# A change to a kernel

A Trainium2 kernel in raw Bass for eight cores. Each change is traced through the code before it is run; then its result is given, and at the end why.

## The inputs

From the reference program:

~~~python
kernel_name = 'mk_seq_postln_d1_jaxref_4096_a33fb0'
def setup_inputs(seed: int = 0):
    np.random.seed(seed)
    _w = jnp.asarray
    def _L0_attn_setup():
        import jax, jax.numpy as jnp
        import numpy as np
        BH = 32
        BW = 32
        key = jax.random.key(seed)
        k1, k2, k3, k4 = jax.random.split(key, 4)
        B, S, K, N = (2, 2048, 4096, 4096)
        data = jax.random.normal(k1, (B, S, K), dtype=jnp.float32)
        weight = jax.random.normal(k2, (N, K), dtype=jnp.float32) * 0.02
        bias = jax.random.normal(k3, (N,), dtype=jnp.float32) * 0.02
        Nb, Kb = (N // BH, K // BW)
        block_on = jax.random.uniform(k4, (Nb, Kb)) < 0.3
        mask = jnp.repeat(jnp.repeat(block_on, BH, axis=0), BW, axis=1).astype(jnp.int32)
        return {'data': data, 'mask': mask, 'weight': weight, 'bias': bias}
    _L0_attn_in = _L0_attn_setup()
    def _L0_ffn_setup():
        import jax, jax.numpy as jnp
        import numpy as np
        E = 8
        R = 16
        TOP_K = 2
        SCALING = 32.0 / 16.0
        D_IN = 4096
        D_OUT = 4096
        key = jax.random.key(seed)
        ks = jax.random.split(key, 6)
        x = jax.random.normal(ks[0], (4, 2048, D_IN), jnp.float32)
        Wb = jax.random.normal(ks[1], (D_OUT, D_IN), jnp.float32) * 0.02
        bias = jax.random.normal(ks[2], (D_OUT,), jnp.float32) * 0.02
        Wr = jax.random.normal(ks[3], (E, D_IN), jnp.float32) * 0.01
        A = jax.random.normal(ks[4], (E, R, D_IN), jnp.float32) * (1.0 / np.sqrt(D_IN))
        Bm = jax.random.normal(ks[5], (E, D_OUT, R), jnp.float32) * 0.01
        return {'x': x, 'Wb': Wb, 'bias': bias, 'Wr': Wr, 'A': A, 'Bm': Bm}
    _L0_ffn_in = _L0_ffn_setup()
    _d = {
        "L0_attn_data": _L0_attn_in["data"],
        "L0_attn_mask": _L0_attn_in["mask"],
        "L0_attn_weight": _L0_attn_in["weight"],
        "L0_attn_bias": _L0_attn_in["bias"],
        "L0_ffn_Wb": _L0_ffn_in["Wb"],
        "L0_ffn_bias": _L0_ffn_in["bias"],
        "L0_ffn_Wr": _L0_ffn_in["Wr"],
        "L0_ffn_A": _L0_ffn_in["A"],
        "L0_ffn_Bm": _L0_ffn_in["Bm"],
    }
    _x0 = _d["L0_attn_data"]
    _d["L0_attn_data"] = jax.random.normal(jax.random.fold_in(jax.random.key(seed), 1), (4, 4096, 4096), dtype=_x0.dtype)
    del _x0
    return _d
~~~

## The kernel

This version passes the check below. Parts that the changes do not touch are left out, as marked.

~~~python
import contextlib
import numpy as np
import ml_dtypes
import concourse.bass as bass
import concourse.mybir as mybir
from concourse.bass_utils import run_bass_kernel_spmd
F32 = mybir.dt.float32
BF16 = mybir.dt.bfloat16
I32 = mybir.dt.int32
AX = mybir.AxisListType.X
ALU = mybir.AluOpType
AF = mybir.ActivationFunctionType
BF = ml_dtypes.bfloat16
D = 4096
KT = D // 128
T = 2048
TW = 512
NTC = T // TW
E = 8
R = 16
ER = E * R
EPS = 1e-5
NCORES = 8
NW = 4
WT = KT + 1
NB = 4
NST = 4
NXR = 4
NSQ = 2
NO = 4
GRP = 4
DIR = 4
def make_units():
    u = [(0, n, tc) for tc in range(4) for n in range(GRP)]
    u += [(0, n, tc) for n in range(GRP, KT - GRP) for tc in range(4)]
    u += [(0, n, tc) for tc in (0, 1) for n in range(KT - GRP, KT)]
    u += [(0, n, tc) for n in range(KT - GRP, KT) for tc in (2, 3)]
    u += [(1, n, tc) for tc in (0, 1) for n in range(GRP)]
    u += [(1, n, tc) for n in range(GRP, KT) for tc in (0, 1)]
    u += [(2, n, tc) for n in range(KT - DIR) for tc in (2, 3)]
    return u
UNITS = make_units()
NO_OF = {u: i + 1 for i, u in enumerate(UNITS)}
L1_UNITS = 128
STATS_AT = (117, 126, 137, 148, 195, 212)
STATS_KT = {126: 8, 212: 28}
SUM_AT = {4 * n - 4: n for n in range(GRP, KT - GRP)}
SUM_AT.update({107: KT - 4, 109: KT - 3, 111: KT - 2, 113: KT - 1})
CLEAR_AT = {4 * n - 2: n for n in range(GRP + 1, KT - GRP)}
CLEAR_AT[12] = GRP
CLEAR_AT.update({108: KT - 4, 110: KT - 3, 112: KT - 2, 114: KT - 1})
LOW_RANK_AT = {165: 2, 172: 3}
NORM_AT = {}
# ... lines 54 to 59 left out
    NORM_AT.setdefault((126, 126, 126, 127, 127, 128, 128)[_p], []
                       ).append((1, _p))
for _p in range(11, 16):
    NORM_AT.setdefault((129, 129, 129, 130, 130)[_p - 11], []).append((1, _p))
POOL_SUMS = [i for i in range(117, 137) if i not in (129, 133)]
L2A_END = 192
NUNITS = len(UNITS)
BLOCKS = 8
GROUPS = 8 * BLOCKS
TURNS = 7
NPS = 8
P2 = 2 * (KT - DIR)
def tile_no(ph, n):
    return ph * KT + n
FIFTH = GRP
EXTRA = 3 * KT - DIR - 1
QT = 4
QW = KT // QT
SLOT, PREV, LOADS = {}, {}, {}
for _i in range(3 * KT):
    if _i in (FIFTH, EXTRA):
        SLOT[_i] = NW + (_i == FIFTH)
    elif _i >= 3 * KT - DIR:
        SLOT[_i] = _i - (3 * KT - DIR)
    else:
        SLOT[_i] = (_i - (_i > FIFTH)) % NW
    _same = [_j for _j in range(_i) if SLOT[_j] == SLOT[_i]]
    PREV[_i] = _same[-1] if _same else None
    LOADS[_i] = len([_j for _j in _same if _j > FIFTH]) + 1
def masked(n, part=QT - 1):
    return QT * n + part + 1 if n <= FIFTH else QT * (FIFTH + 1) + n - FIFTH
LAST_OF_TILE = {}
for _i, (_ph, _n, _tc) in enumerate(UNITS):
    LAST_OF_TILE[tile_no(_ph, _n)] = _i + 1
def build_program():
    nc = bass.Bass("TRN2", target_bir_lowering=False,
                   dynamic_dma_scratch_size=8192)
    def dram_in(name, shape, dt=F32):
        return nc.dram_tensor(name, shape, dt, kind="ExternalInput").ap()
    xk = dram_in("xk", [NTC, 8, 128, 4 * TW])
    mask = dram_in("mask", [KT, 128, 4096], I32)
    w0 = dram_in("w0", [KT, 128, KT * 128])
# ... lines 102 to 107 left out
    out = nc.dram_tensor("out", [2, KT, 128, TW], F32,
                         kind="ExternalOutput").ap()
    outt = nc.dram_tensor("outt", [BLOCKS, 128, D], F32, kind="ExternalOutput").ap()
    rdr = nc.dram_tensor("rdr", [NTC, KT, 128, TW], BF16, kind="Internal").ap()
    udr = nc.dram_tensor("udr", [2, KT, 128, TW], BF16, kind="Internal").ap()
# ... lines 113 to 119 left out
    with contextlib.ExitStack() as st:
        sem = lambda name: st.enter_context(nc.semaphore(name))
        sbuf = lambda name, shape, dt: st.enter_context(
            nc.sbuf_tensor(name, shape, dt))
        psum = lambda name: st.enter_context(
            nc.psum_tensor(name, [128, 512], F32))
        X = sbuf("X", [128, NTC * KT * TW], BF16)
        wall = sbuf("wt", [128, NW * WT * 128], BF16)
        wt = [wall[:, i * WT * 128:(i + 1) * WT * 128] for i in range(NW)]
        wtok = wall[:, :].rearrange("p (i c) -> p i c", c=WT * 128)
        ovA = sbuf("ovA", [128, 4096], BF16)
        ovB = sbuf("ovB", [128, 4096], BF16)
        mstg = [ovA[:, i * 2048:(i + 1) * 2048] for i in range(2)]
        at = ovA[:, :]
        ostg = [ovA[:, i * 1024:(i + 1) * 1024].bitcast(F32) for i in range(NO)]
        xres = [ovB[:, i * TW:(i + 1) * TW] for i in range(NXR)]
        g_t = ovB[:, 0:2048]
        wx = ovB[:, 2048:2560]
        wnx = ovB[:, 2560:3072]
        lorax = ovB[:, 3072:3200]
        tail = X[:, BLOCKS * (KT - DIR) * 128:2 * KT * TW]
        pstg = [tail[:, i * TW:(i + 1) * TW] for i in range(NPS)]
        stg = [sbuf(f"stg{i}", [128, TW], BF16) for i in range(NST)]
        S1 = sbuf("S1", [128, T], F32)
        S2 = sbuf("S2", [128, T], F32)
        sq = [sbuf(f"sq{i}", [128, TW], F32) for i in range(NSQ)]
        ln = sbuf("ln", [128, 4 * TW], F32)
        tmp = ln[:, 0:2 * TW]
        rstd = ln[:, 2 * TW:3 * TW]
        nmr = ln[:, 3 * TW:4 * TW]
        wfifth = ln[:, :].bitcast(BF16)
        lgT = sbuf("lgT", [128, TW], F32)
        ident = sbuf("ident", [128, 128], BF16)
        onesf = sbuf("onesf", [128, 128], F32)
        sel = sbuf("sel", [128, E], F32)
        bat = sbuf("bat", [128, KT], F32)
# ... lines 156 to 165 left out
        wv = sbuf("wv", [128, 4 * E], F32)
        smr = sbuf("smr", [128, 4], F32)
        rsr = sbuf("rsr", [128, 4], F32)
        wn = sbuf("wn", [128, 4 * E], BF16)
        mt = sbuf("mt", [128, 8], F32)
        vt = sbuf("vt", [128, 8], F32)
        rt = sbuf("rt", [128, 8], F32)
        nmt = sbuf("nmt", [128, 8], F32)
        ex = sbuf("ex", [128, 8], F32)
        rs = sbuf("rs", [128, 8], F32)
        rq = sbuf("rq", [128, 8], F32)
        tsum = sbuf("tsum", [128, 16], F32)
        biasl = tmp[:, 0:TW]
        yb = [tmp[:, TW:2 * TW], lgT[:, :]]
        pm = [psum(f"pm{i}") for i in range(NB)]
        ph_ = psum("ph")
        plog = psum("plog")
        pstA = psum("pstA")
        pstB = psum("pstB")
        HEAD = NTC * GRP
        side = [ph_, plog, pstA, pstB]
        def bank_of(i):
            if i < HEAD and (i // GRP) % 2:
                return side[i % NB]
            return pm[i % NB]
        def bank_user(i):
            return max(0, i - 7) if i < HEAD + NB else i - NB + 1
        def xt(tc, kt):
            o = (tc * KT + kt) * TW
            return X[:, o:o + TW]
        def wblk(i, kt):
            if i == EXTRA:
                return lorax if kt == KT else ovA[:, kt * 128:(kt + 1) * 128]
            if i == FIFTH:
                return wfifth[:, kt * 128:(kt + 1) * 128]
            return wt[SLOT[i]][:, kt * 128:(kt + 1) * 128]
        NOT_ = 12
        sums4 = [S[:, j * TW:(j + 1) * TW] for S in (S1, S2) for j in (0, 1)]
        def fstage(g):
            r = g % NOT_
            if r < 4:
                return tail[:, 2 * r * TW:2 * (r + 1) * TW].bitcast(F32)
            if r < 8:
                return ostg[r - 4]
            return sums4[r - 8]
        def xpiece(tc, p):
            o = (tc * KT + 4 * p) * TW
            return X[:, o:o + 4 * TW]
# ... lines 214 to 230 left out
        s_evict = sem("s_evict")
        s_s1 = sem("s_s1")
        s_sq = sem("s_sq")
        s_s2 = sem("s_s2")
        s_st = sem("s_st")
        s_msq = sem("s_msq")
        s_var = sem("s_var")
# ... lines 238 to 246 left out
        s_wn = sem("s_wn")
        s_wexp = sem("s_wexp")
        s_wx = sem("s_wx")
        s_g = sem("s_g")
        s_fin = sem("s_fin")
        s_tp = [sem(f"s_tp{i}") for i in range(NPS)]
        s_fa = sem("s_fa")
        s_fv = sem("s_fv")
        s_nmt = sem("s_nmt")
        s_ot = [sem(f"s_ot{i}") for i in range(NOT_)]
        s_bl = sem("s_bl")
        s_bq = sem("s_bq")
        s_ts = sem("s_ts")
        s_v = sem("s_v")
        block = st.enter_context(nc.Block())
        WB = (KT - DIR) * 128
        def ytok(b, n, tiles):
            o = b * WB + n * 128
            return X[:, o:o + tiles * 128]
        def p2_slot(i):
            k = i - (NUNITS - P2)
            return pstg[k % NPS]
        def acc(b):
            return pm[b % 2]
        @block.gpsimd
        def _(g):
            def load_mask(n):
                for h in range(2):
                    k = 2 * n + h
                    if k >= 2:
                        g.wait_ge(s_mred, k - 1)
                    g.dma_start(mstg[h], mask[n, :, h * 2048:(h + 1) * 2048]
                                ).then_inc(s_mask[h], 16)
            def load_w(ph, n):
                i = tile_no(ph, n)
                if i == EXTRA:
# ... lines 283 to 286 left out
                    g.dma_start(lorax, wb[n, :, KT * 128:WT * 128]
                                ).then_inc(s_w[NW], 16)
                    return
                if PREV[i] is not None:
                    g.wait_ge(s_unit, LAST_OF_TILE[PREV[i]])
                if ph == 0:
                    g.dma_start(wt[SLOT[i]][:, 0:KT * 128], w0[n, :, :]
                                ).then_inc(s_w[SLOT[i]], 16)
                else:
                    g.dma_start(wt[SLOT[i]][:, :], wb[n, :, :]
                                ).then_inc(s_w[SLOT[i]], 16)
            def load_parts(n):
                dst = wfifth if n == FIFTH else wt[SLOT[n]]
                for k in range(QT):
                    c = slice(k * QW * 128, (k + 1) * QW * 128)
                    g.dma_start(dst[:, c], w0[n, :, c]).then_inc(s_wq[n][k], 16)
            def load_x(tc, p):
                g.dma_start(xpiece(tc, p), xk[tc, p, :, :]
                            ).then_inc(s_x[tc][p], 16)
# ... lines 306 to 330 left out
            g.dma_start(wrt[:, 0:KT * E], wr).then_inc(s_wr, 16)
            def sums(no):
                ph, n, tc = UNITS[no - 1]
                sl = slice(tc * TW, (tc + 1) * TW)
                g.wait_ge(s_evict, no)
                g.wait_ge(s_s1, no - 1)
                g.tensor_tensor(S1[:, sl], S1[:, sl],
                                stg[(no - 1) % NST][:, :], ALU.add
                                ).then_inc(s_s1, 1)
                g.wait_ge(s_sq, no)
                g.wait_ge(s_s2, no - 1)
                g.tensor_tensor(S2[:, sl], S2[:, sl],
                                sq[(no - 1) % NSQ][:, :], ALU.add
                                ).then_inc(s_s2, 1)
            done = 0
            for no in POOL_SUMS:
# ... lines 347 to 350 left out
            for i in range(done, 2 * KT - DIR):
                load_w(1 + i // KT, i % KT)
            g.wait_ge(s_x1, NTC * 16)
            g.dma_start(biasl, bl).then_inc(s_bl, 16)
            for i in sorted(range(3 * KT - DIR, 3 * KT), key=PREV.get):
                load_w(2, i - 2 * KT)
        @block.sync
        def _(sy):
# ... lines 359 to 361 left out
            sy.dma_start(ident[:, :], identc).then_inc(s_const[2], 16)
            sy.dma_start(onesf[:, :], onesc).then_inc(s_const[3], 16)
            sy.dma_start(sel[:, :], selc).then_inc(s_const[4], 16)
            def reload(tc):
                sy.wait_ge(s_evict, NO_OF[(0, KT - 1, tc)])
                for p in range(8):
                    for kt in range(4 * p, 4 * p + 4):
                        i = NO_OF[(0, kt, tc)] - 1
                        sy.wait_ge(s_spill[i % NST], 16 * (i // NST + 1))
                    sy.dma_start(
                        xpiece(tc, p).rearrange("p (k t) -> p k t", t=TW),
                        rdr[tc, 4 * p:4 * p + 4, :, :].transpose([1, 0, 2])
                    ).then_inc(s_r[tc % 2][p], 16)
# ... lines 375 to 393 left out
            def fetch(k):
                i = NO_OF[(1, k % KT, k // KT)] - 1
                sy.wait_ge(s_spill[i % NST], 16 * (i // NST + 1))
                if k >= NST:
                    sy.wait_ge(s_fin, k - NST + 1)
                else:
                    sy.wait_ge(s_spill[k % NST], 16 * (L2A_END // NST))
                    sy.wait_ge(s_s1, L2A_END)
                    sy.wait_ge(s_sq, L2A_END)
                sy.dma_start(stg[k % NST][:, :], udr[k // KT, k % KT, :, :]
                             ).then_inc(s_urel[k % NST], 16)
            def store(j):
                sy.wait_ge(s_fin, j + 1)
                sy.dma_start(out[j // KT, j % KT, :, :], ostg[j % NO]
                             ).then_inc(s_out[j % NO], 16)
# ... lines 409 to 411 left out
            for i in range(NUNITS - P2, NUNITS):
                _ph, n, tc = UNITS[i]
                sy.wait_ge(s_evict, i + 1)
                for j in range(4):
                    sy.dma_start_transpose(
                        ytok(4 * (tc - 2) + j, n, 1),
                        p2_slot(i)[:, j * 128:(j + 1) * 128]
                    ).then_inc(s_tp[(i - (NUNITS - P2)) % NPS], 16)
                if 196 <= i + 1 <= 211 or 213 <= i + 1 <= 228:
                    for j in (fin, fin + 1):
# ... lines 422 to 432 left out
            for r in range(NOT_):
                sy.wait_ge(s_ot[r], 16 * len(range(r, GROUPS, NOT_)))
        @block.tensor
        def _(t):
            def stats(k, tc):
                last = NO_OF[(0 if k < 4 else 1 if tc < 2 else 2, KT - 1, tc)]
                t.wait_ge(s_s1, last)
                t.wait_ge(s_s2, last)
                if k == 0:
                    t.wait_ge(s_const[3], 16)
# ... lines 443 to 448 left out
                t.matmul(pstB[:, :], onesf[:, :], S2[:, tc * TW:(tc + 1) * TW],
                         start=True, stop=True).then_inc(s_st, 1)
            def low_rank(tc):
                if tc == 0:
                    t.wait_ge(s_at, 16)
                    t.wait_ge(s_wr, 16)
                else:
                    t.wait_ge(s_g, tc)
                for kt in range(KT):
                    if kt % 2 == 0:
                        t.wait_ge(s_x1, tc * 16 + kt // 2 + 1)
                    mm = t.matmul(ph_[:, :], at[:, kt * ER:(kt + 1) * ER],
                                  xt(tc, kt), start=(kt == 0),
                                  stop=(kt == KT - 1))
                mm.then_inc(s_h, 1)
                for kt in range(KT):
                    j = kt % 4
                    mm = t.matmul(plog[32 * j:32 * j + 32, :],
                                  wrt[:, kt * E:kt * E + 32], xt(tc, kt),
                                  start=(kt < 4), stop=(kt >= KT - 4))
                mm.then_inc(s_lg, 1)
            def by_token(tc):
                if tc == 0:
                    t.wait_ge(s_const[4], 16)
                t.wait_ge(s_lgc, tc + 1)
                for b in range(4):
                    mm = t.matmul(plog[:, b * E:(b + 1) * E],
                                  lgT[:, b * 128:(b + 1) * 128], sel[:, :],
                                  start=True, stop=True)
                mm.then_inc(s_tok, 1)
            def expand(tc):
                if tc == 0:
                    t.wait_ge(s_const[2], 16)
                t.wait_ge(s_wn, tc + 1)
                for b in range(4):
                    mm = t.matmul(plog[:, b * 128:(b + 1) * 128],
                                  wnx[:, b * ER:(b + 1) * ER], ident[:, :],
                                  start=True, stop=True)
                mm.then_inc(s_wexp, 1)
            def lora(i):
                ph, n, tc = UNITS[i]
                t.matmul(pm[i % NB][:, :], wblk(tile_no(ph, n), KT),
                         g_t[:, tc * TW:(tc + 1) * TW],
                         start=False, stop=True).then_inc(s_unit, 1)
            def token_sums():
                t.wait_ge(s_s1, NUNITS)
                t.wait_ge(s_s2, NUNITS)
                for b in range(BLOCKS):
                    o = 2 * TW + b * 128
                    t.matmul(plog[:, b:b + 1], S1[:, o:o + 128], onesf[:, 0:1],
                             start=True, stop=True)
                    mm = t.matmul(plog[:, 8 + b:9 + b], S2[:, o:o + 128],
                                  onesf[:, 0:1], start=True, stop=True)
                mm.then_inc(s_st, 1)
            for tc in range(NTC):
                steps = [((0, 1, 2, 3), range(8))]
                if tc == 0:
                    steps = [((0, 1), range(3)), ((2,), range(3)),
                             ((3,), range(3)), ((0, 1, 2, 3), range(3, 8))]
                for tiles, pieces in steps:
                    for p in pieces:
                        if 0 in tiles:
                            t.wait_ge(s_x[tc][p], 16)
                        for n in tiles:
                            i = tc * GRP + n
                            if tc == 0:
                                t.wait_ge(s_wm, masked(n, 4 * p // QW))
                            if p == 0 and bank_user(i):
                                t.wait_ge(s_evict, bank_user(i))
                            for kt in range(4 * p, 4 * p + 4):
                                mm = t.matmul(
                                    bank_of(i)[:, :],
                                    wt[n][:, kt * 128:(kt + 1) * 128],
                                    xt(tc, kt), start=(kt == 0),
                                    stop=(kt == KT - 1))
                            if p == 7:
                                mm.then_inc(s_unit, 1)
            routed = None
            for i, (ph, n, tc) in enumerate(UNITS):
                if i < HEAD:
                    continue
                if ph == 1 and n == 0:
                    low_rank(tc)
                    routed = (tc, i)
# ... lines 533 to 543 left out
                for kt in range(KT):
# ... lines 545 to 549 left out
                    if routed and i == routed[1] and kt == 16:
                        by_token(routed[0])
                    if routed and i == routed[1] + 1 and kt == 8:
                        expand(routed[0])
                    if i + 1 in STATS_AT and kt == STATS_KT.get(i + 1, 16):
                        k = STATS_AT.index(i + 1)
                        stats(k, k % 4)
                if ph == 0:
                    mm.then_inc(s_unit, 1)
                elif ph == 1 and n == 0:
                    pass
                elif ph == 1 and n == 1 and routed[1] == i - 1:
                    t.wait_ge(s_g, tc + 1)
                    lora(i - 1)
                    lora(i)
                else:
                    if (ph, n) == (2, 0):
                        t.wait_ge(s_g, tc + 1)
                    lora(i)
            for j in range(3 * KT - DIR, 3 * KT):
                t.wait_ge(s_w[SLOT[j]], 16 * LOADS[j])
            for b in range(BLOCKS):
                tc, o = 2 + b // 4, (b % 4) * 128
                t.wait_ge(s_evict, NUNITS - NB + 1 + b if b < 2
                          else NUNITS + b - 1)
                for kt in range(KT):
                    t.matmul(acc(b)[:, :], xt(tc, kt)[:, o:o + 128],
                             wtok[:, :, kt * 128:(kt + 1) * 128],
                             start=(kt == 0), stop=False)
                    if b == 0 and kt == 16:
                        token_sums()
                for j in range(DIR):
                    t.matmul(acc(b)[:, j * 128:(j + 1) * 128],
                             xt(tc, KT - DIR + j)[:, o:o + 128], ident[:, :],
                             start=False, stop=False)
                t.matmul(acc(b)[:, :], g_t[:, tc * TW + o:tc * TW + o + 128],
                         wtok[:, :, KT * 128:WT * 128],
                         start=False, stop=True).then_inc(s_unit, 1)
        @block.vector
        def _(v):
            vn = [0]
            def step(inst):
                inst.then_inc(s_v, 1)
                vn[0] += 1
                v.wait_ge(s_v, vn[0])
            def sum_mask(n):
                for h in range(2):
                    v.wait_ge(s_mask[h], 16 * (n + 1))
                    v.tensor_reduce(
                        bs[:, 2 * h:2 * h + 2].unsqueeze(2),
                        mstg[h].rearrange("p (b e) -> p b e", e=1024),
                        AX, ALU.add).then_inc(s_mred, 1)
                v.wait_ge(s_mred, 2 * n + 2)
                step(v.tensor_scalar(q[n % 2][:, :], bs[:, :], 0.0, None,
                                     ALU.is_gt))
            def clear_weights(n):
                tile = wfifth if n == FIFTH else wt[SLOT[n]]
                parts = QT if n <= FIFTH else 1
                for k in range(parts):
                    if n <= FIFTH:
                        v.wait_ge(s_wq[n][k], 16)
                    else:
                        v.wait_ge(s_w[SLOT[n]], 16 * LOADS[n])
                    size = KT * 128 // parts
                    w = tile[:, k * size:(k + 1) * size].rearrange(
                        "p (k m) -> p k m", m=128)
                    for b in range(4):
                        wsl = w[:, :, b * 32:(b + 1) * 32]
                        mm = v.tensor_scalar(wsl, wsl, q[n % 2][:, b:b + 1],
                                             None, ALU.mult)
                        if b < 3:
                            mm.then_inc(s_v, 1)
                            vn[0] += 1
                        else:
                            v.wait_ge(s_v, vn[0])
                            mm.then_inc(s_wm, 1)
            def evict(i):
                ph, n, tc = UNITS[i]
                bank = bank_of(i)[:, :]
                sqr = sq[i % NSQ][:, :]
                v.wait_ge(s_unit, i + 1)
                if ph == 2:
                    k = i - (NUNITS - P2)
                    dst = p2_slot(i)
                    if k >= NPS:
                        v.wait_ge(s_sq, i - NPS + 1)
                        v.wait_ge(s_tp[k % NPS], 64 * (k // NPS))
                else:
                    dst = stg[i % NST][:, :]
                    if i >= NST:
                        v.wait_ge(s_s1, i - NST + 1)
                        v.wait_ge(s_sq, i - NST + 1)
                        v.wait_ge(s_spill[i % NST], 16 * (i // NST))
                if ph == 0:
                    v.wait_ge(s_xres[i % NXR], 64 * (i // NXR + 1))
                    v.scalar_tensor_tensor(
                        dst, bank, bat[:, n:n + 1], xres[i % NXR],
                        ALU.add, ALU.add).then_inc(s_evict, 1)
                else:
                    v.scalar_tensor_tensor(
                        dst, bank, bft[:, n:n + 1], xt(tc, n),
                        ALU.add, ALU.add).then_inc(s_evict, 1)
                sl = slice(tc * TW, (tc + 1) * TW)
                if i + 1 in POOL_SUMS:
                    return
                v.wait_ge(s_evict, i + 1)
                v.wait_ge(s_s1, i)
                if n == 0:
                    v.tensor_copy(S1[:, sl], dst).then_inc(s_s1, 1)
                else:
                    v.tensor_tensor(S1[:, sl], S1[:, sl], dst,
                                    ALU.add).then_inc(s_s1, 1)
                v.wait_ge(s_sq, i + 1)
                v.wait_ge(s_s2, i)
                if n == 0:
                    v.tensor_copy(S2[:, sl], sqr).then_inc(s_s2, 1)
                else:
                    v.tensor_tensor(S2[:, sl], S2[:, sl], sqr,
                                    ALU.add).then_inc(s_s2, 1)
            def moments(k):
                v.wait_ge(s_msq, k + 1)
                step(v.scalar_tensor_tensor(rstd[:, :], pstB[:, :], 1.0 / D,
                                            nmr[:, :], ALU.mult,
                                            ALU.subtract))
                v.tensor_scalar(rstd[:, :], rstd[:, :], 0.0, EPS,
                                ALU.max, ALU.add).then_inc(s_var, 1)
                v.wait_ge(s_rstd, k + 1)
                step(v.scalar_tensor_tensor(pstA[:, :], pstA[:, :], 1.0 / D,
                                            rstd[:, :], ALU.mult, ALU.mult))
            def normalise(tc, p):
                if p % 2 == 0:
# ... lines 681 to 692 left out
            def copy_logits(tc):
                v.wait_ge(s_lg, tc + 1)
                if tc:
                    v.wait_ge(s_tok, tc)
                v.tensor_copy(lgT[:, :], plog[:, :]).then_inc(s_lgc, 1)
            def route(tc):
                v.wait_ge(s_tok, tc + 1)
# ... lines 700 to 715 left out
                v.wait_ge(s_exp, tc + 1)
                step(v.tensor_tensor(wv[:, :], exr[:, :], msk[:, :], ALU.mult))
                step(v.reduce_sum(smr[:, :].unsqueeze(2), wv3, axis=AX))
                step(v.reciprocal(rsr[:, :], smr[:, :]))
                step(v.scalar_tensor_tensor(
                    wn[:, :].rearrange("p (b e) -> p b e", e=E), wv3, 2.0,
                    wide(rsr), ALU.mult, ALU.mult))
                if tc:
                    v.wait_ge(s_wexp, tc)
# ... lines 725 to 728 left out
            def weigh(tc):
                v.wait_ge(s_wx, tc + 1)
                v.wait_ge(s_h, tc + 1)
                v.tensor_tensor(g_t[:, tc * TW:(tc + 1) * TW], ph_[:, :], wx,
                                ALU.mult).then_inc(s_g, 1)
            def final(j):
                v.wait_ge(s_urel[j % NST], 16 * (j // NST + 1))
                src = stg[j % NST][:, :]
                dst = ostg[j % NO]
                if j == 0:
                    v.wait_ge(s_h, 4)
                if j >= NO:
                    v.wait_ge(s_out[j % NO], 16 * (j // NO))
                step(v.tensor_tensor(dst, src, pstB[:, :], ALU.mult))
                v.tensor_tensor(dst, dst, pstA[:, :],
                                ALU.subtract).then_inc(s_fin, 1)
            def block_evict(b):
                no = NUNITS + 1 + b
                v.wait_ge(s_unit, no)
                if b == 0:
                    v.wait_ge(s_bl, 16)
                v.scalar_tensor_tensor(yb[b % 2], acc(b)[:, :], 1.0, biasl,
                                       ALU.mult, ALU.add,
                                       accum_out=rs[:, b:b + 1]
                                       ).then_inc(s_evict, 1)
                v.wait_ge(s_evict, no)
            def block_moments(b):
                c = slice(b, b + 1)
                step(v.tensor_scalar(nmt[:, c], rs[:, c], -1.0 / D, tsum[:, c],
                                     ALU.mult, ALU.add))
                step(v.scalar_tensor_tensor(ex[:, c], nmt[:, c], nmt[:, c],
                                            tsum[:, 8 + b:9 + b], ALU.mult,
                                            ALU.subtract))
                v.wait_ge(s_bq, b + 1)
                v.tensor_scalar(vt[:, c], rq[:, c], ex[:, c], EPS,
                                ALU.subtract, ALU.max).then_inc(s_var, 1)
            def finish(g):
                b = g // 8
                v.wait_ge(s_rstd, 7 + b)
                if g >= NOT_:
                    v.wait_ge(s_ot[g % NOT_], 16 * (g // NOT_))
                src = ytok(b, 4 * (g % 8), 4) if g % 8 < TURNS else yb[b % 2]
                v.tensor_scalar(fstage(g), src, nmt[:, b:b + 1],
                                rt[:, b:b + 1], ALU.add, ALU.mult
                                ).then_inc(s_fv, 1)
            v.memset(wrt[:, KT * E:KT * E + 24], 0.0).then_inc(s_zero, 1)
            fin = 0
            for i, (ph, n, tc) in enumerate(UNITS):
                no = i + 1
                if i == 0:
                    for j in range(GRP):
# ... lines 780 to 782 left out
                    v.wait_ge(s_const[1], 16)
                if ph == 1 and n == 0 and tc == 0:
                    normalise(1, 7)
                    copy_logits(0)
# ... lines 787 to 790 left out
                    normalise(1, 10)
                if ph == 1 and n == 0 and tc == 1:
                    copy_logits(1)
                    route(1)
                    weigh(1)
                if i in LOW_RANK_AT:
                    copy_logits(LOW_RANK_AT[i])
                    route(LOW_RANK_AT[i])
                    weigh(LOW_RANK_AT[i])
                if no in STATS_AT:
                    moments(STATS_AT.index(no))
                evict(i)
                if no in SUM_AT:
                    sum_mask(SUM_AT[no])
                if no in CLEAR_AT:
                    clear_weights(CLEAR_AT[no])
                for q_ in NORM_AT.get(no, ()):
                    normalise(*q_)
                if 196 <= no <= 211 or 213 <= no <= 228:
                    final(fin)
                    final(fin + 1)
                    fin += 2
            v.wait_ge(s_st, 7)
            v.tensor_scalar(tsum[:, 0:8], plog[:, 0:8], -1.0 / D, None, ALU.mult
                            ).then_inc(s_ts, 1)
            v.tensor_scalar(tsum[:, 8:16], plog[:, 8:16], 1.0 / D, EPS,
                            ALU.mult, ALU.add).then_inc(s_ts, 1)
            v.wait_ge(s_ts, 2)
            for r in range(NPS):
                v.wait_ge(s_tp[r], 64 * len(range(r, P2, NPS)))
            for b in range(BLOCKS):
                block_evict(b)
                block_moments(b)
                for q_ in range(1, 8, 2):
                    finish(8 * b + q_)
        @block.scalar
        def _(sc):
            from concourse.hw_specs import get_activation_tables
            for idx, (nm, funcs) in enumerate(
                    get_activation_tables(nc.m.arch).items()):
                if nm == "natural_log_exp_and_others":
                    sc.add_instruction(mybir.InstLoadActFuncSet(
                        name=nc.get_next_instruction_name(),
                        act_func_set_id=idx, ins=[], outs=[]))
                    break
            def deviation(k):
                sc.wait_ge(s_st, k + 1)
                sc.activation(nmr[:, :], pstA[:, :], AF.Square, scale=1.0 / D
                              ).then_inc(s_msq, 1)
                sc.wait_ge(s_var, k + 1)
                sc.activation(nmr[:, :], rstd[:, :], AF.Ln).then_inc(s_ln, 1)
                sc.wait_ge(s_ln, k + 1)
                sc.activation(pstB[:, :], nmr[:, :], AF.Exp, scale=-0.5)
                sc.activation(rstd[:, :], nmr[:, :], AF.Exp, scale=-0.5
                              ).then_inc(s_rstd, 1)
            def block_deviation(b):
                c = slice(b, b + 1)
                sc.wait_ge(s_evict, NUNITS + 1 + b)
                if b == 0:
                    sc.wait_ge(s_s2, NUNITS)
                sc.activation(sq[0][:, :], yb[b % 2], AF.Square,
                              scale=D ** -0.5, accum_out=rq[:, c]
                              ).then_inc(s_bq, 1)
                sc.wait_ge(s_var, 7 + b)
                sc.activation(rt[:, c], vt[:, c], AF.Ln).then_inc(s_ln, 1)
                sc.wait_ge(s_ln, 7 + b)
                sc.activation(rt[:, c], rt[:, c], AF.Exp, scale=-0.5
                              ).then_inc(s_rstd, 1)
                sc.wait_ge(s_rstd, 7 + b)
                sc.activation(mt[:, c], nmt[:, c], AF.Identity,
                              scale=rt[:, c]).then_inc(s_nmt, 1)
            def finish(g):
                b = g // 8
                sc.wait_ge(s_nmt, b + 1)
                if g >= NOT_:
                    sc.wait_ge(s_ot[g % NOT_], 16 * (g // NOT_))
                sc.activation(fstage(g), ytok(b, 4 * (g % 8), 4), AF.Identity,
                              scale=rt[:, b:b + 1], bias=mt[:, b:b + 1]
                              ).then_inc(s_fa, 1)
            def exponentials(tc):
                sc.wait_ge(s_dlt, tc + 1)
                sc.activation(exr[:, :], dlt[:, :], AF.Exp).then_inc(s_exp, 1)
                sc.wait_ge(s_wexp, tc + 1)
                if tc:
                    sc.wait_ge(s_g, tc)
                sc.activation(wx, plog[:, :], AF.Copy).then_inc(s_wx, 1)
            for i, (ph, n, tc) in enumerate(UNITS):
                no = i + 1
                if ph == 1 and n == 0:
                    exponentials(tc)
                if i in LOW_RANK_AT:
                    exponentials(LOW_RANK_AT[i])
                if no in STATS_AT:
                    deviation(STATS_AT.index(no))
                src = p2_slot(i) if ph == 2 else stg[i % NST][:, :]
                sc.wait_ge(s_evict, no)
                if i >= NSQ:
                    sc.wait_ge(s_s2, i - NSQ + 1)
                sc.activation(sq[i % NSQ][:, :], src,
                              AF.Square).then_inc(s_sq, 1)
                if ph == 0:
                    sc.dma_start(rdr[tc, n, :, :], src
                                 ).then_inc(s_spill[i % NST], 16)
                if ph == 1:
                    sc.dma_start(udr[tc, n, :, :], src
                                 ).then_inc(s_spill[i % NST], 16)
            for r in range(NPS):
                sc.wait_ge(s_tp[r], 64 * len(range(r, P2, NPS)))
            for b in range(BLOCKS):
                block_deviation(b)
                for q_ in range(0, 8, 2):
                    finish(8 * b + q_)
    return nc
def kernel(L0_attn_data, L0_attn_mask, L0_attn_weight, L0_attn_bias,
           L0_ffn_Wb, L0_ffn_bias, L0_ffn_Wr, L0_ffn_A, L0_ffn_Bm):
    f32 = lambda a: np.asarray(a, dtype=np.float32)
    cont = np.ascontiguousarray
    x = f32(L0_attn_data).reshape(NCORES, NTC, TW, D)
    w0 = f32(L0_attn_weight).reshape(KT, 128, 128, 32).transpose(0, 2, 3, 1)
    mask = np.asarray(L0_attn_mask, dtype=np.int32).reshape(
        KT, 4, 32, 128, 32).transpose(0, 3, 1, 2, 4)
    wb = f32(L0_ffn_Wb).reshape(KT, 128, KT, 128).transpose(0, 3, 2, 1)
    bm = f32(L0_ffn_Bm).reshape(E, KT, 128, R).transpose(1, 0, 3, 2)
    wb = np.concatenate([wb, bm.reshape(KT, ER, 1, 128)], axis=2)
    common = {
        "mask": cont(mask.reshape(KT, 128, 4096)),
        "w0": cont(w0.reshape(KT, 128, KT * 128)),
        "wb": cont(wb.reshape(KT, 128, WT * 128)),
        "ba": cont(f32(L0_attn_bias).reshape(KT, 128).T),
        "bf": cont(f32(L0_ffn_bias).reshape(KT, 128).T),
        "bl": cont(np.broadcast_to(f32(L0_ffn_bias)[D - DIR * 128:],
                                   (128, DIR * 128))),
        "wr": cont(f32(L0_ffn_Wr).reshape(E, KT, 128).transpose(2, 1, 0)
                   .reshape(128, KT * E)),
        "am": cont(f32(L0_ffn_A).reshape(ER, KT, 128).transpose(2, 1, 0)
                   .reshape(128, KT * ER)),
    }
    in_maps = []
    for c in range(NCORES):
        m = dict(common)
        xc = x[c]
        m["xk"] = cont(xc.reshape(NTC, TW, 128, 8, 4).transpose(0, 3, 2, 4, 1)
                       .reshape(NTC, 8, 128, 4 * TW))
        in_maps.append(m)
    nc = build_program()
    res = run_bass_kernel_spmd(nc, in_maps, core_ids=list(range(NCORES)))
    shards = [np.concatenate(
        [np.asarray(r["out"]).transpose(0, 3, 1, 2).reshape(2 * TW, D),
         np.asarray(r["outt"]).reshape(2 * TW, D)], axis=0)
        for r in res.results]
    full = np.concatenate(shards, axis=0)
    return full.reshape(L0_attn_data.shape[0], L0_attn_data.shape[1], D)
~~~

## The check

Each version is built for the chip and then run in the instruction-level simulator with its race detector on. The run must end, and the outputs must be finite and agree with the reference within bounds. A version can fail by a data race, a semaphore race, a deadlock, NaN or inf, wrong values, a read of memory that it has not written, or a refusal by the build. The simulator fills memory that was never written with NaN and refuses most reads of bytes that still belong to an earlier tile.

## Change 1, to the kernel above

~~~diff
--- before.py
+++ after.py
@@ -69,6 +69,8 @@
 TURNS = 7
 NPS = 8
 P2 = 2 * (KT - DIR)
+PT = (KT - DIR) // 4
+PART_AT = {212 + 14 * _m + _b: (_m, _b) for _m in range(3) for _b in range(BLOCKS)}
 def tile_no(ph, n):
     return ph * KT + n
 FIFTH = GRP
@@ -138,6 +140,7 @@
         wnx = ovB[:, 2560:3072]
         lorax = ovB[:, 3072:3200]
         tail = X[:, BLOCKS * (KT - DIR) * 128:2 * KT * TW]
+        junk = ovB[:, 2048:2048 + PT * 128]
         pstg = [tail[:, i * TW:(i + 1) * TW] for i in range(NPS)]
         stg = [sbuf(f"stg{i}", [128, TW], BF16) for i in range(NST)]
         S1 = sbuf("S1", [128, T], F32)
@@ -175,6 +178,8 @@
         rs = sbuf("rs", [128, 8], F32)
         rq = sbuf("rq", [128, 8], F32)
         tsum = sbuf("tsum", [128, 16], F32)
+        pr = sbuf("pr", [128, 4 * BLOCKS], F32)
+        pq = sbuf("pq", [128, 4 * BLOCKS], F32)
         biasl = tmp[:, 0:TW]
         yb = [tmp[:, TW:2 * TW], lgT[:, :]]
         pm = [psum(f"pm{i}") for i in range(NB)]
@@ -256,13 +261,17 @@
         s_ot = [sem(f"s_ot{i}") for i in range(NOT_)]
         s_bl = sem("s_bl")
         s_bq = sem("s_bq")
-        s_ts = sem("s_ts")
+        s_bp = sem("s_bp")
         s_v = sem("s_v")
         block = st.enter_context(nc.Block())
         WB = (KT - DIR) * 128
         def ytok(b, n, tiles):
             o = b * WB + n * 128
             return X[:, o:o + tiles * 128]
+        def turned(m, b):
+            last = 2 * (PT * m + PT - 1) + b // 4
+            return [(r, len(range(r, last + 1, NPS)))
+                    for r in range(b // 4, NPS, 2)]
         def p2_slot(i):
             k = i - (NUNITS - P2)
             return pstg[k % NPS]
@@ -490,16 +499,6 @@
                 t.matmul(pm[i % NB][:, :], wblk(tile_no(ph, n), KT),
                          g_t[:, tc * TW:(tc + 1) * TW],
                          start=False, stop=True).then_inc(s_unit, 1)
-            def token_sums():
-                t.wait_ge(s_s1, NUNITS)
-                t.wait_ge(s_s2, NUNITS)
-                for b in range(BLOCKS):
-                    o = 2 * TW + b * 128
-                    t.matmul(plog[:, b:b + 1], S1[:, o:o + 128], onesf[:, 0:1],
-                             start=True, stop=True)
-                    mm = t.matmul(plog[:, 8 + b:9 + b], S2[:, o:o + 128],
-                                  onesf[:, 0:1], start=True, stop=True)
-                mm.then_inc(s_st, 1)
             for tc in range(NTC):
                 steps = [((0, 1, 2, 3), range(8))]
                 if tc == 0:
@@ -576,8 +575,6 @@
                     t.matmul(acc(b)[:, :], xt(tc, kt)[:, o:o + 128],
                              wtok[:, :, kt * 128:(kt + 1) * 128],
                              start=(kt == 0), stop=False)
-                    if b == 0 and kt == 16:
-                        token_sums()
                 for j in range(DIR):
                     t.matmul(acc(b)[:, j * 128:(j + 1) * 128],
                              xt(tc, KT - DIR + j)[:, o:o + 128], ident[:, :],
@@ -632,7 +629,6 @@
                     k = i - (NUNITS - P2)
                     dst = p2_slot(i)
                     if k >= NPS:
-                        v.wait_ge(s_sq, i - NPS + 1)
                         v.wait_ge(s_tp[k % NPS], 64 * (k // NPS))
                 else:
                     dst = stg[i % NST][:, :]
@@ -650,7 +646,7 @@
                         dst, bank, bft[:, n:n + 1], xt(tc, n),
                         ALU.add, ALU.add).then_inc(s_evict, 1)
                 sl = slice(tc * TW, (tc + 1) * TW)
-                if i + 1 in POOL_SUMS:
+                if ph == 2 or i + 1 in POOL_SUMS:
                     return
                 v.wait_ge(s_evict, i + 1)
                 v.wait_ge(s_s1, i)
@@ -742,6 +738,19 @@
                 step(v.tensor_tensor(dst, src, pstB[:, :], ALU.mult))
                 v.tensor_tensor(dst, dst, pstA[:, :],
                                 ALU.subtract).then_inc(s_fin, 1)
+            def part_sums(m, b):
+                for r, k in turned(m, b):
+                    v.wait_ge(s_tp[r], 64 * k)
+                step(v.reduce_sum(pr[:, 4 * b + m:4 * b + m + 1],
+                                  ytok(b, PT * m, PT), axis=AX))
+            def total(b):
+                c, d = slice(b, b + 1), slice(8 + b, 9 + b)
+                step(v.reduce_sum(tsum[:, c], pr[:, 4 * b:4 * b + 4], axis=AX))
+                step(v.tensor_scalar(tsum[:, c], tsum[:, c], -1.0 / D, None,
+                                     ALU.mult))
+                v.wait_ge(s_bp, 3 * BLOCKS + b + 1)
+                step(v.reduce_sum(tsum[:, d], pq[:, 4 * b:4 * b + 4], axis=AX))
+                step(v.tensor_scalar(tsum[:, d], tsum[:, d], EPS, None, ALU.add))
             def block_evict(b):
                 no = NUNITS + 1 + b
                 v.wait_ge(s_unit, no)
@@ -800,6 +809,8 @@
                 if no in STATS_AT:
                     moments(STATS_AT.index(no))
                 evict(i)
+                if no in PART_AT:
+                    part_sums(*PART_AT[no])
                 if no in SUM_AT:
                     sum_mask(SUM_AT[no])
                 if no in CLEAR_AT:
@@ -810,19 +821,18 @@
                     final(fin)
                     final(fin + 1)
                     fin += 2
-            v.wait_ge(s_st, 7)
-            v.tensor_scalar(tsum[:, 0:8], plog[:, 0:8], -1.0 / D, None, ALU.mult
-                            ).then_inc(s_ts, 1)
-            v.tensor_scalar(tsum[:, 8:16], plog[:, 8:16], 1.0 / D, EPS,
-                            ALU.mult, ALU.add).then_inc(s_ts, 1)
-            v.wait_ge(s_ts, 2)
+            for b in range(4):
+                part_sums(3, b)
             for r in range(NPS):
                 v.wait_ge(s_tp[r], 64 * len(range(r, P2, NPS)))
             for b in range(BLOCKS):
+                total(b)
                 block_evict(b)
                 block_moments(b)
                 for q_ in range(1, 8, 2):
                     finish(8 * b + q_)
+                if b < 4:
+                    part_sums(3, b + 4)
         @block.scalar
         def _(sc):
             from concourse.hw_specs import get_activation_tables
@@ -843,11 +853,24 @@
                 sc.activation(pstB[:, :], nmr[:, :], AF.Exp, scale=-0.5)
                 sc.activation(rstd[:, :], nmr[:, :], AF.Exp, scale=-0.5
                               ).then_inc(s_rstd, 1)
+            bp = [0]
+            def part_squares(m, b):
+                if bp[0]:
+                    sc.wait_ge(s_bp, bp[0])
+                bp[0] += 1
+                for r, k in turned(m, b):
+                    sc.wait_ge(s_tp[r], 64 * k)
+                if (m, b) == (0, 0):
+                    sc.wait_ge(s_g, NTC)
+                sc.activation(junk, ytok(b, PT * m, PT), AF.Square,
+                              scale=D ** -0.5,
+                              accum_out=pq[:, 4 * b + m:4 * b + m + 1]
+                              ).then_inc(s_bp, 1)
             def block_deviation(b):
                 c = slice(b, b + 1)
                 sc.wait_ge(s_evict, NUNITS + 1 + b)
                 if b == 0:
-                    sc.wait_ge(s_s2, NUNITS)
+                    sc.wait_ge(s_s2, L2A_END)
                 sc.activation(sq[0][:, :], yb[b % 2], AF.Square,
                               scale=D ** -0.5, accum_out=rq[:, c]
                               ).then_inc(s_bq, 1)
@@ -882,7 +905,11 @@
                     exponentials(LOW_RANK_AT[i])
                 if no in STATS_AT:
                     deviation(STATS_AT.index(no))
-                src = p2_slot(i) if ph == 2 else stg[i % NST][:, :]
+                if no in PART_AT:
+                    part_squares(*PART_AT[no])
+                if ph == 2:
+                    continue
+                src = stg[i % NST][:, :]
                 sc.wait_ge(s_evict, no)
                 if i >= NSQ:
                     sc.wait_ge(s_s2, i - NSQ + 1)
@@ -894,12 +921,16 @@
                 if ph == 1:
                     sc.dma_start(udr[tc, n, :, :], src
                                  ).then_inc(s_spill[i % NST], 16)
+            for b in range(4):
+                part_squares(3, b)
             for r in range(NPS):
                 sc.wait_ge(s_tp[r], 64 * len(range(r, P2, NPS)))
             for b in range(BLOCKS):
                 block_deviation(b)
                 for q_ in range(0, 8, 2):
                     finish(8 * b + q_)
+                if b < 4:
+                    part_squares(3, b + 4)
     return nc
 def kernel(L0_attn_data, L0_attn_mask, L0_attn_weight, L0_attn_bias,
            L0_ffn_Wb, L0_ffn_bias, L0_ffn_Wr, L0_ffn_A, L0_ffn_Bm):
~~~

### Trace

1. The hunks, in the diff's order.
- Constants: `PT` = 28 // 4 = 7. `PART_AT` has keys 212..219 (m=0), 226..233 (m=1) and 240..247 (m=2).
- `junk` = ovB[:, 2048:2944].
- New SBUF tensors `pr` and `pq`, [128, 32] F32 each.
- `s_ts` becomes `s_bp`. A helper `turned` is added.
- TensorE: `token_sums` and its call go (`s_s1`, `s_s2`, `s_st`, plog).
- Vector `evict`: the `s_sq` wait goes, and ph 2 returns before the S1/S2 sums.
- Vector: `part_sums` and `total` are added. The `s_st` 7 and `s_ts` block goes.
- Scalar: `part_squares` is added. `block_deviation(0)` waits `s_s2` for L2A_END. ph 2 skips the `s_evict` wait, the square and `s_sq`.

2. Unit numbers. Phase 0 has 16+96+8+8 = 128 units and phase 1 has 8+56 = 64, so L2A_END = 192. Phase 2 has 28·2 = 56, so NUNITS = 248. Phase 2 unit k = 2n + (tc-2) has number 193+k.

3. Does `turned` name the last transpose of each part? For m=0, b=0, last = 12 (tile 6, tc 2, number 205), and r in 0,2,4,6 gets counts 2,2,2,1, so `s_tp[0]` >= 128. For m=0, b=4, last = 13 with r in 1,3,5,7. For m=1, last is 26/27 (219/220), read from 226 on. For m=2 it is 40/41 (233/234), read from 240 on. For m=3 it is 54/55; slot 6 has range(6,55,8), 7 entries, 448, which is its final total. A slot holds only one parity of k, so blocks 0..3 (tc 2) belong to the even slots. Counts match.

4. Could `s_tp[r]` reach 64·c with increments of a later group? The Trainium skill's DMA page warns that two DMAs in flight on one semaphore can fill each other's count. Four transposes add 16 each, so a full 64 needs all four. The next group on slot r follows `evict` of k+8, which keeps `v.wait_ge(s_tp[k % NPS], 64 * (k // NPS))`. A later group starts only after the full count, which answers the question for the Scalar waits too.

5. Can the new waits hang? Vector at 212 waits for transposes of unit 205. Sync issues those after `s_evict` 205 and the store work of earlier units, whose `s_fin` increments come from `final` calls Vector has already issued. Sync's lines 422 to 432 are left out and unchanged. The m=3 sums wait on 247/248, after every `evict` is issued. Scalar at 212 runs `deviation(5)` first, whose `s_var` 6 comes from `moments(5)`, issued before `evict` and `part_sums` of 212. No cycle appears.

6. Who waits for `s_s1`, `s_s2` or `s_sq` above 192, now that phase 2 adds nothing? `stats(4,0)` takes NO_OF[(1,31,0)] = 191 and `stats(5,1)` takes 192; `fetch` takes L2A_END. The waits for NUNITS sat in `token_sums` and `block_deviation(0)`; one is removed, the other lowered. No printed wait is stranded.

7. `s_st` now ends at 6. `deviation(k)` needs k+1, at most 6, and `v.wait_ge(s_st, 7)` is gone. `s_rstd` and `s_ln` still receive six from deviations and `s_var` six from `moments`, so 7+b remains right.

8. Is a pstg slot free without the `s_sq` wait? Its other readers were Scalar's square through `src = p2_slot(i)` and Vector's own S1 sum in `evict`; both are removed. The transposes are the remaining readers, covered by `s_tp`. The first eight writes land on xt(1,24..31). Vector's own residual reads of those are covered by the `v.wait_ge(s_evict, i + 1)` that follows each in `evict`; their matmul reads precede the `s_unit` values already waited for.

9. What did Scalar's removed `s_evict` waits protect? It can now reach `deviation(4)` right after unit 192. It waits `s_st` 5 there, and Vector had finished with `nmr` before `s_var` 4. In `deviation(5)` `nmr` is written after `s_st` 6, and its earlier Vector reader finished in a `step` before `s_var` 5. `rstd` is written after `s_var` 6, which follows Vector's own read in `moments(4)`. pstA and pstB are rewritten first by `stats(5)` on TensorE, whose guard against `final` falls in lines 443 to 448, left out and unchanged.

10. `junk` covers wx (2048:2560) and the first 384 columns of wnx (2560:3072). g_t ends at 2048 and lorax begins at 3072, so both stay clear. Readers are `weigh` (wx) and `expand` (wnx). The first call waits `s_g` 4: four `weigh` calls done, and each follows `s_wx`, which follows `s_wexp`. Later calls wait for the previous `s_bp`, so successive junk writes are ordered.

11. `s_bp` values: 24 calls in the loop, then (3,0)..(3,3) give 25..28, then (3,4)..(3,7) after blocks 0..3 give 29..32. `total(b)` waits 25+b: block 0 needs 25, block 4 needs 29, issued by Scalar after its block 0 work, which needs only Vector's block 0. Block 7 needs 32, issued after block 3. Vector itself runs `part_sums(3,7)` after block 3 too. All four columns 4b..4b+3 of `pr` and `pq` are written before they are read.

12. Same-engine reads after writes: `part_sums` and every instruction of `total` sit in `step`, with a wait on `s_v`. `block_moments` reads `tsum` after the last of them. This matches the vector page's warning that DRAIN gives no visibility.

13. Values. `pr` sums 4·7·128 = 3584 features per token; `total` multiplies by -1/D. `pq` accumulates (y·D^-0.5)² = y²/D, then adds EPS. The old `tsum` held -ΣS1/D and ΣS2/D + EPS over the same bf16 values. The last 512 features still come from `rs` and `rq`. The formula in `block_moments` is unchanged.

14. Operands. `reduce_sum` takes [128,896] bf16 to [128,1] F32, and [128,4] F32 to [128,1]. The Square writes bf16 SBUF of equal length with an F32 accumulator, the form `block_deviation` has. `ytok(7,21,7)` ends at 7·3584+3584 = 28672, where tail begins.

15. Reuse at the end. sq[0]: `s_s2` 192 covers Vector's last read. S1/S2 columns 0:1024 become fstage slots 8..11, first at g=8; both writing engines are past `s_st` 6, after the last TensorE reads. tail is overwritten only after all `s_tp` waits; the m=3 parts left for blocks 4..7 read below 28672.

16. TensorE loses waits for `s_s1` and `s_s2`. acc(0) = pm[0] still waits `s_evict` 245 and acc(1) 246; nothing writes plog now.

17. Space per partition. X 131072, wt 33792, ovA+ovB 16384, stg 4096, S1+S2 16384, sq 4096, ln 8192, lgT 2048, ident/onesf/sel/bat 928: 216992. The small printed tensors from wv to tsum add 528, giving 217520. 224 KiB less the 8192 scratch is 221184, leaving 3664. `pr` and `pq` take 256. The tensors in lines 156 to 165 are left out (wrt alone needs 560), so an exact total cannot be formed; their visible uses are small.

18. Weighing. No fault is found. The riskiest new access is the junk write over wx and wnx, held by `sc.wait_ge(s_g, NTC)`; next is reading `ytok` while later transposes are in flight, held by `turned`. What risk remains lies in the unprinted lines. The forecast is that the version passes.

Verdict before the run: it passes the check (chance of passing: 88 in 100).

### Result

The version passed the check.

## Why change 1 passed

A near version failed with a data race:

~~~text
RaceCondition: Single-core race (core 0)
WRITE(X) without proper synchronization with prior op READ(X) that updates s_tp7 to 400, but this WRITE only waited on s_tp7 >= 384. The prior op is SDMA packets on HWDGE queue of SP (qSPDynamicHW) engines 0,1,2,3,4,5,6,7,8,9,10,11,12,13,14,15 (#897 on engine 0).
Prior Instruction I-1968 :  SP DmaTransposeAnt out=[dt.bfloat16@X_set+17792:[[65536, 128], [1, 128]]] in=[dt.bfloat16@X_set+32256:[[65536, 128], [1, 128]]] tile_src_rows=16 tile_src_cols=128  update:S[s_tp7]+=16
[cut]
~~~

From that version to this one:

~~~diff
--- before.py
+++ after.py
@@ -824,4 +824,6 @@
             for b in range(4):
                 part_sums(3, b)
+            for r in range(NPS):
+                v.wait_ge(s_tp[r], 64 * len(range(r, P2, NPS)))
             for b in range(BLOCKS):
                 total(b)
@@ -922,4 +924,6 @@
             for b in range(4):
                 part_squares(3, b)
+            for r in range(NPS):
+                sc.wait_ge(s_tp[r], 64 * len(range(r, P2, NPS)))
             for b in range(BLOCKS):
                 block_deviation(b)
~~~

The easiest place to break is the reuse of `tail` as output staging. `fstage(3)` is `tail[:, 6 * TW:8 * TW]`, which is pstg slots 6 and 7. Vector's `finish(3)` writes it during block 0. Before that, `part_sums(3, b)` for b = 0 to 3 waits only on even slots, because `turned` gives `range(b // 4, NPS, 2)`. The odd slots of part 3 are not awaited until `part_sums(3, 4)`, after block 0.

The loop `v.wait_ge(s_tp[r], 64 * len(range(r, P2, NPS)))` closes this. It asks every slot for 64 · 7 = 448 before any block, and Scalar has the same loop.

The near version lacks both loops. Its message names a read at X+32256 = 28672 + 7 · 512, slot 7, with output at 17792 = 4 · 3584 + 27 · 128. That is block 4, tile 27: k = 55, the last unit. Its first transpose takes `s_tp7` from 384 to 400. The 384 is what `evict` waited for that unit, 64 · (55 // 8). The message prints no writer; Vector's `finish(3)` is the likely one. The deciding rule comes from the code's own overlap and the message: a slot may be overwritten only after all transposes that read it have completed.

On a chip. No chip run of this version is shown, and a pass in the simulator leaves that open.

The trace in hindsight. The forecast was right. Step 15 decided it: `tail` is overwritten only after all `s_tp` waits. Step 3's parity count shows why the part waits alone would not do, though step 18 ranked `junk` as the riskiest access instead.

Step 14 is loose in "the form `block_deviation` has": that Square writes F32 into `sq[0]`, so only the Square with an F32 `accum_out` is shared, not the bf16 output.

Step 17 is false in "The small printed tensors from wv to tsum add 528, giving 217520": `wv` to `tsum` add 128 + 16 + 16 + 64 + 7 · 32 + 64 = 512, giving 217504, and the remainder is 3680, not 3664.

Steps 5, 9 and 17 rest partly on left-out lines; the pass settles their doubts about a hang, the guard on pstA and pstB, and space, as far as the simulator and build go.

To carry over. When per-part semaphore waits are added beside a full wait on all slots, check which slots each part wait covers. Here the parts before block 0 cover one parity, so a wait that covers the other slots' transposes must come before the buffers are reused as staging.
